# A change to a kernel

A Trainium2 kernel in Tile. Each change is traced through the code before it is run; then its result is given, and at the end why.

## The inputs

The reference program's inputs, by name, type and shape:

~~~text
x: float32 [4, 512, 288]
cond_1152: float32 [4, 288]
L0_cond_P: float32 [288, 64]
L0_cond_W: float32 [2016, 288]
L0_cond_b: float32 [2016]
L1_cond_W_qkv: float32 [288, 864]
L1_cond_b_qkv: float32 [864]
L1_cond_W_proj: float32 [288, 288]
L1_cond_b_proj: float32 [288]
L1_cond_W_fc1: float32 [288, 1152]
L1_cond_b_fc1: float32 [1152]
L1_cond_W_fc2: float32 [1152, 288]
L1_cond_b_fc2: float32 [288]
L1_cond_W_ada: float32 [288, 1728]
L1_cond_b_ada: float32 [1728]
L2_cond_w_qkv: float32 [288, 864]
L2_cond_b_qkv: float32 [864]
L2_cond_w_proj: float32 [288, 288]
L2_cond_b_proj: float32 [288]
L2_cond_qn_g: float32 [18]
L2_cond_qn_b: float32 [18]
L2_cond_kn_g: float32 [18]
L2_cond_kn_b: float32 [18]
L2_cond_w1: float32 [288, 1152]
L2_cond_b1: float32 [1152]
L2_cond_w2: float32 [1152, 288]
L2_cond_b2: float32 [288]
L2_cond_w_ada: float32 [288, 1728]
L2_cond_b_ada: float32 [1728]
L3_cond_w_adaln: float32 [288, 1728]
L3_cond_b_adaln: float32 [1728]
L3_cond_w_qkv: float32 [288, 864]
L3_cond_b_qkv: float32 [864]
L3_cond_w_proj: float32 [288, 288]
L3_cond_b_proj: float32 [288]
L3_cond_w_gate: float32 [288, 4]
L3_cond_w1: float32 [4, 288, 1152]
L3_cond_b1: float32 [4, 1152]
L3_cond_w2: float32 [4, 1152, 288]
L3_cond_b2: float32 [4, 288]
~~~

## The kernel

This version passes the check below. Parts that the changes do not touch are left out, as marked.

~~~python
import itertools
from contextlib import ExitStack
import concourse.bass as bass
import concourse.tile as tile
from concourse import mybir
from concourse._compat import with_exitstack
from concourse.masks import make_identity
F32 = mybir.dt.float32
AF = mybir.ActivationFunctionType
ALU = mybir.AluOpType
AX = mybir.AxisListType
PSUM = bass.MemoryType.PSUM
B, T, C = 4, 512, 288
NT = 4
KC, KP = 3, 96
KW, TAIL, STRIPS = 2, 32, 3
H, HD, HS = 16, 18, 32
VS = HD + 1
NG = 4
HP = 7
QP = HP * HD
QK = 2 * C
NQ = -(-QK // QP)
NO = -(-C // QP)
LO = C - (NO - 1) * QP
FF = 1152
NF = FF // 128
NE = 4
D = 64
NSK = D * (D - 1) // 2
SQUARINGS = 16
ORDER = 10
SCALE = HD ** -0.5
DIAG = 1e-30
@with_exitstack
def cond_seq_kernel(ctx: ExitStack, tc: tile.TileContext, a: dict, out: bass.AP):
    nc = tc.nc
    pinned = [False]
    class InOrder:
        def __init__(self, engine):
            self.engine = engine
        def __getattr__(self, name):
            f = getattr(self.engine, name)
            def call(*args, **kw):
                ins = f(*args, **kw)
                return tc.keep_in_program_order(ins) if pinned[0] else ins
            return call
    vector, scalar = InOrder(nc.vector), InOrder(nc.scalar)
    matmul, transpose = InOrder(nc.tensor).matmul, InOrder(nc.tensor).transpose
    dma = nc.sync.dma_start
    ctx.enter_context(nc.allow_non_contiguous_dma(reason="small vectors and padded heads"))
# ... lines 52 to 58 stand in the diff
        return ps.tile([128, 2, 512], F32, tag="big", name=name)
    def pacc(name):
        return ps.tile([128, 512], F32, tag="acc", name=name, bufs=1)
    def row(v):
        return v.rearrange("(o n) -> o n", o=1)
    P_in = const.tile([KP, KC, D], F32, name="P_in")
    dma(P_in, a["L0_cond_P"].rearrange("(k p) d -> p k d", p=KP))
    cond = const.tile([B, C], F32, name="cond")
    nc.scalar.dma_start(cond, a["cond_1152"])
    x = []
    for b in range(B):
        xb = const.tile([128, NT, C], F32, name=f"x{b}")
        nc.scalar.dma_start(xb, a["x"][b].rearrange("(p j) c -> p j c", j=NT))
        x.append(xb)
    ident = const.tile([128, 128], F32, name="ident")
    make_identity(nc, ident)
    ones = const.tile([1, 128], F32, name="ones")
    nc.gpsimd.memset(ones, 1.0)
    eps6 = const.tile([128, 1], F32, name="eps6")
# ... lines 78 to 93 stand in the diff
        nc.gpsimd.affine_select(
# ... lines 95 to 101 stand in the diff
        return slice(i * TAIL, (i + 1) * TAIL)
    WA, WM = [], []
    def load(t, src):
        tc.keep_in_program_order(dma(t, src))
    def load_features(t, src):
        load(t[:, 0:KW, :], src[0:KW * 128].rearrange("(k p) n -> p k n", p=128))
        for i in range(STRIPS):
            load(t[strip(i), KW, :], src[KW * 128:])
    def load_attn(l, w_qkv, b_qkv, w_proj, b_proj):
        w_qkv, b_qkv, w_proj, b_proj = a[w_qkv], a[b_qkv], a[w_proj], a[b_proj]
        wqk = wattn.tile([128, KW + 1, QK], F32, tag="wqk", name=f"wqk{l}")
        load_features(wqk, w_qkv[:, 0:QK])
        wv = wattn.tile([128, KW + 1, C], F32, tag="wv", name=f"wv{l}")
        load_features(wv, w_qkv[:, QK:])
        brow = wattn.tile([1, QK], F32, tag="brow", name=f"brow{l}", bufs=1)
        load(brow, row(b_qkv[0:QK]))
        wp = wattn.tile([QP, NO, C], F32, tag="wp", name=f"wp{l}")
        nc.gpsimd.memset(wp[0:64, NO - 1, :], 0.0)
        bv = wattn.tile([QP, NO, 64], F32, tag="bv", name=f"bv{l}", bufs=1)
        nc.gpsimd.memset(bv, 0.0)
        for t, src in ((wp, w_proj), (bv[:, :, LO:LO + 1], b_qkv[QK:].rearrange("(n o) -> n o", o=1))):
            load(t[:, 0:NO - 1, :], src[0:(NO - 1) * QP].rearrange("(m p) n -> p m n", p=QP))
            load(t[0:LO, NO - 1, :], src[(NO - 1) * QP:])
        load(wp[LO:LO + 1, NO - 1, :], row(b_proj))
        return wqk, wv, wp, brow, bv
    def to_columns(name, r):
        p = pmm(f"p_{name}")
        for m in range(NQ):
# ... lines 130 to 152 stand in the diff
            r = slice(0, QP if m < NO - 1 else LO)
# ... lines 154 to 159 stand in the diff
        pool = pool or wmlp
        t1 = pool.tile([128, KW + 1, FF], F32, tag="w1", name=f"w1_{l}")
        load_features(t1, w1)
        t4 = pool.tile([128, NF], F32, tag="b1", name=f"b1_{l}")
        load(t4, b1.rearrange("(f p) -> p f", p=128))
# ... lines 165 to 170 stand in the diff
    nc.gpsimd.memset(scT[KP:KP + 1, KC - 1, :], 1.0)
    pt = pmm("p_sc")
    for k in range(KC):
        transpose(pt[:KP, k * B:(k + 1) * B], sc[:, k * KP:(k + 1) * KP], ident[:B, :B])
    nc.vector.tensor_copy(scT[0:KP].rearrange("p k b -> p (k b)"), pt[:KP, :KC * B])
    modT = []
    grow = const.tile([6 * B, C], F32, name="grow")
    gbias = const.tile([6 * B, C], F32, name="gbias")
# ... lines 179 to 184 stand in the diff
            w = 128 if k < KW else TAIL
            for j in range(NT):
                transpose(p[:w, j * 128:(j + 1) * 128], src[j][:, k * 128:k * 128 + w], ident)
            for i in range(1 if k < KW else strips):
                r = slice(i * TAIL, i * TAIL + w)
                scalar.activation(dst[r, k, :], p[:w, :], AF.Identity, bias=bias[r, k, b:b + 1], scale=scale[r, k, b:b + 1])
            yield
    with tc.tile_pool(name="l0", bufs=1) as l0, tc.tile_pool(name="l0w", bufs=2) as l0w, \
            tc.tile_pool(name="scratch", bufs=1, space=bass.MemoryType.DRAM) as scratch:
        X = l0.tile([D, 2 * D], F32, name="X")
        At = l0.tile([D, C], F32, name="At")
        Wt = l0.tile([D, D], F32, name="Wt")
        pt = pmm("p_G")
        for k in range(KC):
            matmul(pt[:D, :D], P_in[:, k, :], P_in[:, k, :], start=(k == 0), stop=(k == KC - 1))
        nc.vector.scalar_tensor_tensor(X[:, :D], ident[:D, :D], DIAG, pt[:D, :D], ALU.mult, ALU.add)
        nc.vector.tensor_copy(X[:, D:], ident[:D, :D])
        pt = pmm("p_At")
        for k in range(KC):
            transpose(pt[:D, k * KP:(k + 1) * KP], P_in[:, k, :], ident[:KP, :KP])
        nc.vector.tensor_copy(Wt, pt[:D, :D])
        nc.scalar.copy(At, pt[:D, :C])
        minus = l0.tile([D, D], F32, name="minus")
# ... lines 208 to 215 stand in the diff
        Hs = l0.tile([D, D], F32, name="Hs")
        def to_all(name, i, src):
# ... lines 218 to 301 stand in the diff
                for m in range(4):
                    for h in range(2):
                        r = slice(h * D, (h + 1) * D)
                        matmul(p[r, m * D:(m + 1) * D], left[r, (m + 2) % 4, :], right[r, m, :],
                                         start=True, stop=True)
                return p[:, :4 * D]
# ... lines 308 to 444 stand in the diff
        for j in range(NT):
            while after is not None and (after, j) not in done:
                yield False
            s6 = work.tile([128, 6], F32, tag="s6", name=f"s6_{l}_{part}_{b}_{j}", bufs=4)
            vector.bn_stats(s6, x[b][:, j, :])
            vector.bn_aggr(mv[:, j, :], s6)
            yield True
        r = work.tile([128, 2, NT], F32, tag="rstd", name=f"rstd{l}_{part}_{b}")
        y, t, var = r[:, 0, :], r[:, 1, :], mv[:, :, 1]
        scalar.activation(y, var, AF.Ln, bias=eps6)
        scalar.activation(y, y, AF.Exp, scale=-0.5)
        yield True
        vector.scalar_tensor_tensor(t, var, 1e-6, y, ALU.add, ALU.mult)
        vector.tensor_mul(t, t, y)
        vector.tensor_scalar(t, t, -0.5, 1.5, ALU.mult, ALU.add)
        vector.tensor_mul(y, y, t)
        yield True
        for j in range(NT):
            t = work.tile([128, C], F32, tag="xn", name=f"xn{l}_{part}_{b}_{j}", bufs=8)
            vector.tensor_scalar(t, x[b][:, j, :], mv[:, j, 0:1], y[:, j:j + 1], ALU.subtract, ALU.mult)
            xn.append(t)
            yield True
        XN[l, part, b] = xn
    XN, done = {}, set()
    def layernorm(l, part, b, dst, norm):
        for _ in norm:
            pass
        for _ in to_featT(dst, b, XN.pop((l, part, b)), modT[l][:, 2 * part + 1], modT[l][:, 2 * part], 2 + part):
# ... lines 473 to 478 left out
    def gate(l, part, b):
        p = to_tokens(l, part, b, grow)
        t = work.tile([128, C], F32, tag="gate", name=f"gate{l}_{part}_{b}")
# ... lines 482 to 484 left out
        t = work.tile([128, C], F32, tag="gated", name=f"gated{l}_{part}_{b}_{j}", bufs=3)
        vector.tensor_mul(t, src, g)
        nc.gpsimd.tensor_add(x[b][:, j, :], x[b][:, j, :], t)
    def hidden(pool, tag, bufs, l, b, h, w1, b1, func, between=lambda: None):
        gs = []
        for f0 in range(0, NF, 3):
            p = pbig(f"p_h{l}_{b}_{f0}")
            p = [p[:, 0, :], p[:, 1, :], pmm(f"p_h{l}_{b}_{f0 + 2}")]
            cols = [slice((f0 + i) * 128, (f0 + i + 1) * 128) for i in range(3)]
# ... lines 494 to 498 left out
            for i in range(3):
                f = f0 + i
                if f % 2 == 0:
                    t = pool.tile([128, 2, T], F32, tag=tag, name=f"hid{l}_{b}_{f}", bufs=bufs)
                scalar.activation(t[:, f % 2, :], p[i], func, bias=b1[:, f:f + 1])
                gs.append(t[:, f % 2, :])
            if f0 == 0:
                between()
        return gs
    def mlp_out(l, b, j, gs, w2):
        p = pmm(f"p_y{l}_{b}_{j}")
# ... lines 510 to 557 stand in the diff
            h = hT[0]
            yield from layernorm(l, 0, b, h, norm)
            qd = scratch.tile([2 * H, HD, T], F32, tag="qd", name=f"qd{n}")
            flat = qd.rearrange("h d t -> (h d) t")
            def qk_job(m):
                w = min(QP, QK - m * QP)
                cols = slice(m * QP, m * QP + w)
                p = pmm(f"p_qk{n}_{m}")
                def evict():
# ... lines 567 to 573 stand in the diff
                        scalar.activation(sq, p[0:w], AF.Square, bias=bias)
                        vector.tensor_scalar(t, p[0:w], bias, None, ALU.add)
                        yield 0.0
                        pv = pmm(f"p_var{n}_{m}")
                        matmul(pv[0:w], varsel.rearrange("p h d -> p (h d)")[0:w, 0:w], sq, start=True, stop=True)
                        scalar.activation(rs, pv[0:w], AF.Ln, bias=eps5[0:w])
                        scalar.activation(rs, rs, AF.Exp, scale=-0.5)
                        yield 0.86
                        vector.scalar_tensor_tensor(t, t, gains[0][0:w, m:m + 1], rs, ALU.mult, ALU.mult)
                        nc.gpsimd.tensor_scalar(t, t, gains[1][0:w, m:m + 1], None, ALU.add)
# ... lines 584 to 592 left out
            for i in range(0, len(jobs), 2):
                pair = []
                for job, arg in jobs[i:i + 2]:
                    p, cost, operands, evict = job(arg)
                    for k in range(KW):
                        matmul(p, *operands(k, slice(0, 128)), start=(k == 0), stop=False)
                        yield cost
                    pair.append((p, operands, evict))
                for q, (p, operands, evict) in enumerate(pair):
                    matmul(p, *operands(KW, strip(q)), start=False, stop=True)
                later = [e for e in [evict() for p, operands, evict in pair] if next(e, None) is not None]
                yield 0.95
                for e in later:
                    yield from e
                if i <= NQ - 1 < i + 2:
                    src = qd.rearrange("(s g i) d t -> s i d g t", s=2, i=4)
# ... lines 609 to 615 stand in the diff
            n, g = divmod(G, NG)
            j, hp = divmod(step, 2)
            p = pbig(f"p_s{G}_{step}")
            for i in range(2):
                r = slice((2 * hp + i) * HS, (2 * hp + i + 1) * HS)
                matmul(p[:, i, :], Q[n % 2][r, g, j * 128:(j + 1) * 128], K[n % 2][r, g, :], start=True, stop=True)
            vector.tensor_reduce(M[G % 2][:, j, 2 * hp:2 * hp + 2, HD:HD + 1], p, AX.X, ALU.max)
        def take_maxima(G):
            n, g = divmod(G, NG)
# ... lines 625 to 681 left out
        def mlp(n):
            l, b = divmod(n, B)
            w1, w2, b1 = WM[l]
# ... lines 685 to 720 left out
        def give_values():
# ... lines 722 to 728 left out
            if c == NT - 1:
# ... lines 730 to 732 left out
                if g == 0:
                    S[n] = (scratch.tile([H, T], F32, tag="sd", name=f"sd{n}"),
                            scratch.tile([H, HD, T], F32, tag="od", name=f"od{n}"))
# ... lines 736 to 743 left out
        def first_ready(gens):
            while gens:
                for g in list(gens):
                    did = next(g, None)
                    if did:
                        break
                    if did is None:
                        gens.remove(g)
                yield
        def until_none(gen):
            for cost in gen:
                if cost is None:
# ... lines 756 to 768 stand in the diff
            maxima(*divmod(t, 8))
            if t == 8:
                take_maxima(0)
            next(norm, None)
        for n in range(NB):
            l, b = divmod(n, B)
            last = n and divmod(n - 1, B)
            fill, side, total = [], [], 0.0
            if n == 1 or n == B + 1:
# ... lines 778 to 784 stand in the diff
                total += 15.3 + (4.5 if (n + 1) // B == 1 else 0.0)
            if n:
                inverse = invert(n - 1)
                side.append(at_steps(inverse, "..I..I.....III"))
                fill.append(finish(n - 1, inverse))
                total += 6.4
            if n + 1 < NB:
                fill.append(new)
                total += 5.7
            if n and last[0] < 2:
                norm2 = normalize(last[0], 1, last[1], n - 1)
# ... lines 796 to 807 stand in the diff
                WM.append(load_mlp(1, "L2_cond_w1", "L2_cond_b1", "L2_cond_w2"))
            if n == 2 * B:
                WM.append(expert(0))
        give_values()
# ... lines 812 to 817 stand in the diff
        load_features(wg, a["L3_cond_w_gate"])
        b2e = pool.tile([NE, C], F32, name="b2e")
        load(b2e, a["L3_cond_b2"])
        hT += [pool.tile([128, KW + 1, T], F32, name=f"hT{i}") for i in range(2, B)]
        for b in range(B):
            for _ in layernorm(l, 1, b, hT[b], normalize(l, 1, b)):
                pass
        p = pacc("p_logit")
# ... lines 826 to 893 left out
def kernel(**inputs):
# ... lines 895 to 906 left out
    for i, (shape, dtype) in enumerate(_OUTS):
        dt = _mybir.dt.from_np(_np.dtype(dtype))
        outs.append(nc.dram_tensor(f"out_{i}_dram", shape, dt, kind="ExternalOutput").ap())
# ... lines 910 to 913 left out
~~~

## The check

Each version is built for the chip and then run in the instruction-level simulator with its race detector on. The run must end, and the outputs must be finite and agree with the reference within bounds. A version can fail by a data race, a semaphore race, a deadlock, NaN or inf, wrong values, a read of memory that it has not written, or a refusal by the build. The simulator fills memory that was never written with NaN and refuses most reads of bytes that still belong to an earlier tile. Tile gives a tile its slot at its first write; tiles of one tag take their slots in the order in which the code first writes them, while other ready work may be reordered; a deadlock over slots is found when the kernel is built. The race detector takes semaphore waits and drains, with what follows from them, as order. Queue order serves between TensorE's matmuls and transposes, except in the row-tile case below; on another engine it does not order a compute instruction's write after an earlier compute instruction's read, whatever the distance. It also counts as data races, when nothing orders them, two engines on one PSUM bank and 32-partition quadrant, reads included; two matmuls from different row tiles of one tiling mode into one bank and quadrant; and two Pool instructions in which different Q7 cores both read or both write the same 16 partitions, the cores being counted from each operand's start partition. A wait on an engine's compute instruction covers its earlier compute instructions. Most reads of SBUF or PSUM bytes last written under another tensor's name are refused, padding included.

## Change 1, to the kernel above

~~~diff
--- before.py
+++ after.py
@@ -52,7 +52,11 @@
     const = ctx.enter_context(tc.tile_pool(name="const", bufs=1))
     wattn = ctx.enter_context(tc.tile_pool(name="wattn", bufs=2))
     wmlp = ctx.enter_context(tc.tile_pool(name="wmlp", bufs=1))
+    work = ctx.enter_context(tc.tile_pool(name="work", bufs=2))
+    mods = ctx.enter_context(tc.tile_pool(name="mods", bufs=1))
     ps = ctx.enter_context(tc.tile_pool(name="ps", bufs=2, space=PSUM))
+    blocks = ctx.enter_context(ExitStack())
+    fixed = blocks.enter_context(tc.tile_pool(name="fixed", bufs=1))
     def pmm(name):
         return ps.tile([128, 512], F32, tag="mm", name=name, bufs=3)
     def pbig(name):
@@ -78,16 +82,6 @@
     nc.gpsimd.memset(eps6, 1e-6)
     eps5 = const.tile([128, 1], F32, name="eps5")
     nc.gpsimd.memset(eps5, 1e-5)
-    sumsel = const.tile([128, NG, H], F32, name="sumsel")
-    nc.gpsimd.memset(sumsel, 0.0)
-    for g in range(NG):
-        nc.gpsimd.affine_select(
-            out=sumsel[:, g, 4 * g:4 * g + 4], in_=sumsel[:, g, 4 * g:4 * g + 4],
-            compare_op=ALU.not_equal, fill=1.0, base=-HD,
-            pattern=[[-HS, 4]], channel_multiplier=1,
-        )
-    ones18 = const.tile([128, 1], F32, name="ones18")
-    nc.vector.tensor_reduce(ones18, sumsel[:, 0, 0:4], AX.X, ALU.add)
     varsel = const.tile([QP, HP, HD], F32, name="varsel")
     nc.gpsimd.memset(varsel, 1.0 / HD)
     for base, mult in ((0, 1), (HD - 1, -1)):
@@ -95,7 +89,13 @@
             out=varsel, in_=varsel, compare_op=ALU.is_ge, fill=0.0, base=base,
             pattern=[[-mult * HD, HP], [0, HD]], channel_multiplier=mult,
         )
+    scol = const.tile([QP, NQ], F32, name="scol")
+    nc.gpsimd.memset(scol, 1.0)
+    nc.gpsimd.memset(scol[:, 0:C // QP], SCALE)
+    nc.gpsimd.memset(scol[0:C % QP, C // QP:C // QP + 1], SCALE)
     hT = [const.tile([128, KW + 1, T], F32, name=f"hT{i}") for i in range(2)]
+    def two_rows(t, c0, c1, w):
+        return bass.AP(tensor=t.tensor, offset=t.offset + c0, ap=[[c1 - c0, 2], [t.ap[0][0], t.shape[0]], [1, w]])
     def kk(k):
         return KP + 1 if k == KC - 1 else KP
     def strip(i):
@@ -130,23 +130,20 @@
             w = min(QP, QK - m * QP)
             matmul(p[0:w, m:m + 1], r[:, m * QP:m * QP + w], ones[:, 0:1], start=True, stop=True)
         t = const.tile([QP, NQ], F32, name=name)
+        nc.gpsimd.memset(t, 0.0)
         scalar.copy(t[:, 0:NQ - 1], p[0:QP, 0:NQ - 1])
         scalar.copy(t[0:w, NQ - 1:NQ], p[0:w, NQ - 1:NQ])
         return t
-    def prepare_attn(l):
-        wqk, wv, wp, brow, bv = WA[l]
+    def center_heads(l):
+        wqk, brow = WA[l][0], WA[l][3]
         parts = wqk[:, 0:KW, :], wqk[0:STRIPS * TAIL, KW:, :]
-        if l == 1:
-            for i, t in enumerate([w.rearrange("p k (h d) -> p (k h) d", d=HD) for w in parts]
-                                  + [brow.rearrange("p (h d) -> p h d", d=HD)]):
-                m = wattn.tile([t.shape[0], t.shape[1], 1], F32, tag=f"wmean{i}", name=f"wmean{i}", bufs=1)
-                nc.vector.tensor_reduce(m, t, AX.X, ALU.add)
-                nc.gpsimd.tensor_scalar_mul(m, m, -1.0 / HD)
-                nc.gpsimd.tensor_add(t, t, m.to_broadcast(list(t.shape)))
-        else:
-            for t in (*(w[:, :, 0:C] for w in parts), brow[:, 0:C]):
-                nc.gpsimd.tensor_scalar_mul(t, t, SCALE)
-    def prepare_attn2(l):
+        for i, t in enumerate([w.rearrange("p k (h d) -> p (k h) d", d=HD) for w in parts]
+                              + [brow.rearrange("p (h d) -> p h d", d=HD)]):
+            m = wattn.tile([t.shape[0], t.shape[1], 1], F32, tag=f"wmean{i}", name=f"wmean{i}", bufs=1)
+            nc.vector.tensor_reduce(m, t, AX.X, ALU.add)
+            nc.gpsimd.tensor_scalar_mul(m, m, -1.0 / HD)
+            nc.gpsimd.tensor_add(t, t, m.to_broadcast(list(t.shape)))
+    def prepare_biases(l):
         wqk, wv, wp, brow, bv = WA[l]
         p = pmm(f"p_bv{l}")
         for m in range(NO):
@@ -154,6 +151,8 @@
             matmul(p[0:64, :C], bv[r, m, :], wp[r, m, :], start=(m == 0), stop=(m == NO - 1))
         vector.tensor_add(wp[0:64, NO - 1, :], wp[0:64, NO - 1, :], p[0:64, :C])
         QB[l] = to_columns(f"qkb{l}", brow)
+        if l != 1:
+            vector.tensor_mul(QB[l], QB[l], scol)
     QB = {}
     def load_mlp(l, w1, b1, w2, pool=None):
         w1, b1, w2 = (a[v] if isinstance(v, str) else v for v in (w1, b1, w2))
@@ -165,6 +164,34 @@
         t2 = pool.tile([128, NF, C], F32, tag="w2", name=f"w2_{l}")
         load(t2, w2.rearrange("(f p) n -> p f n", p=128))
         return t1, t2, t4
+    Q = [fixed.tile([128, NG, T], F32, name=f"Q{i}") for i in range(2)]
+    K = [fixed.tile([128, NG, T], F32, name=f"K{i}") for i in range(2)]
+    VW = [fixed.tile([128, NT, VS * H + HS - VS], F32, name=f"V{i}") for i in range(2)]
+    V = [t[:, :, 0:VS * H].rearrange("p j (h r) -> p j h r", r=VS) for t in VW]
+    M = [fixed.tile([128, NT, 4, HS], F32, name=f"M{i}") for i in range(2)]
+    oc = fixed.tile([QP, NO, T], F32, name="oc")
+    rows = ctx.enter_context(tc.tile_pool(name="rows", bufs=1, space=bass.MemoryType.DRAM))
+    zero_row = rows.tile([4, NG * T], F32, name="zero_row")
+    one_row = rows.tile([4, NG * T], F32, name="one_row")
+    def clear():
+        for t in M:
+            nc.gpsimd.memset(t, 0.0)
+        nc.gpsimd.memset(oc[0:64, NO - 1, :], 1.0)
+        dma(one_row.rearrange("a (b t) -> (a b) t", t=T), oc[0:16, NO - 1, :])
+        for i in range(2):
+            for t in (Q[i], K[i]):
+                t = t.rearrange("p g t -> p (g t)")
+                scalar.activation(t, ident[:, 0:1].to_broadcast([128, NG * T]), AF.Copy, scale=0.0)
+                yield
+            if i == 0:
+                dma(zero_row, Q[0][0:4].rearrange("p g t -> p (g t)"))
+            dma(K[i].rearrange("(i r) g t -> i r (g t)", r=HS)[:, HD], one_row)
+        for i in range(2):
+            scalar.activation(VW[i].rearrange("p j n -> p (j n)"),
+                              ident[:, 0:1].to_broadcast([128, NT * VW[i].shape[-1]]), AF.Copy, scale=0.0)
+            for j in range(NT):
+                nc.gpsimd.memset(V[i][:, j, :, HD:VS], 1.0)
+            yield
     sc = const.tile([B, C], F32, name="sc")
     nc.scalar.activation(sc, cond, AF.Silu)
     scT = const.tile([KP + 1, KC, B], F32, name="scT")
@@ -179,6 +206,55 @@
     nc.gpsimd.memset(gbias, 0.0)
     for l, name in enumerate(("L1_cond_b_fc2", "L2_cond_b2")):
         nc.scalar.dma_start(gbias[(2 * l + 1) * B:(2 * l + 2) * B, :], row(a[name]).to_broadcast([B, C]))
+    md = mods.tile([128, C], F32, name="md")
+    nc.gpsimd.memset(md, 0.0)
+    was = {}
+    def load_ada(n):
+        w, bias = (("L1_cond_W_ada", "L1_cond_b_ada"), ("L2_cond_w_ada", "L2_cond_b_ada"),
+                   ("L3_cond_w_adaln", "L3_cond_b_adaln"))[n // 2]
+        wa = was[n] = borrow(n % 2, f"wa{n}", KP + 1, 3 * KC * C).rearrange("p (k n) -> p k n", k=KC)
+        cols = slice(n % 2 * 3 * C, (n % 2 + 1) * 3 * C)
+        load(wa[0:KP], a[w][:, cols].rearrange("(k p) n -> p k n", p=KP))
+        load(wa[KP:KP + 1, KC - 1, :], row(a[bias][cols]))
+    def borrow(i, name, p, n):
+        shape, tag = (([128, KW + 1, FF], "w1"), ([128, NF, C], "w2"))[i]
+        t = wmlp.tile(shape, F32, tag=tag, name=name)
+        return t.rearrange("p k n -> p (k n)")[0:p, 0:n]
+    def modulations(ns):
+        for n in ns:
+            l, half = divmod(n, 2)
+            if half == 0:
+                mt = mts[l] = const.tile([128, 4, KW + 1, B], F32, name=f"modT{l}")
+                nc.gpsimd.memset(mt, 0.0)
+            gr = mods.tile([B, C], F32, tag="gr", name=f"gr{n}")
+            p = pmm(f"p_mod{n}")
+            for k in range(KC):
+                for s in range(3):
+                    matmul(p[s * 32:s * 32 + B, :C], scT[0:kk(k), k, :],
+                           was[n][0:kk(k), k, s * C:(s + 1) * C], start=(k == 0), stop=(k == KC - 1))
+                yield 0.5
+            for s in range(2):
+                q = (2 * half + s) * 32
+                scalar.copy(md[q:q + B], p[s * 32:s * 32 + B, :C])
+            scalar.copy(gr, p[64:64 + B, :C])
+            dma(grow[(n * B):(n + 1) * B, :], gr)
+            if n + 2 < 6:
+                load_ada(n + 2)
+            if half:
+                pt = pmm(f"p_modT{l}")
+                for k in range(KW + 1):
+                    w = 128 if k < KW else TAIL
+                    transpose(pt[:w, k * 128:(k + 1) * 128], md[:, k * 128:k * 128 + w], ident)
+                    for i in range(1 if k < KW else STRIPS):
+                        scalar.copy(mts[l][i * TAIL:i * TAIL + w, :, k, :],
+                                    pt[:w, k * 128:(k + 1) * 128].rearrange("p (s r) -> p s r", r=32)[:, :, :B])
+                for s in (1, 3):
+                    nc.gpsimd.tensor_scalar_add(mts[l][:, s], mts[l][:, s], 1.0)
+                modT.append(mts[l])
+                yield 0.6
+    mts = {}
+    def preload():
+        tc.keep_in_program_order(nc.scalar.preload_act_table_set("natural_log_exp_and_others"))
     def to_featT(dst, b, src, scale, bias, strips):
         for k in range(KW + 1):
             p = pmm(f"p_t{b}_{k}")
@@ -208,8 +284,6 @@
         nc.gpsimd.memset(minus, -1.0)
         nc.gpsimd.affine_select(out=minus, in_=minus, compare_op=ALU.is_gt, fill=0.0, base=0,
                                 pattern=[[-1, D]], channel_multiplier=1)
-        U = l0.tile([KP, KC, D], F32, name="U")
-        QT = l0.tile([D, C], F32, name="QT")
         Fm = l0.tile([D, D], F32, name="Fm")
         Nm = l0.tile([D, D], F32, name="Nm")
         Rh = l0.tile([D, D], F32, name="Rh")
@@ -218,84 +292,85 @@
             p = pbig(name)[:D, 0, :src.shape[-1]]
             matmul(p, ident[:D, i:i + 1].to_broadcast([D, D]), src, start=True, stop=True)
             return p
-        dve = tc.keep_in_program_order
         def gram_step(i):
             bc = to_all(f"g_bc{i}", i, X[:, i:i + D + 1])
             rn = l0w.tile([D, 1], F32, tag="rn", name=f"rn{i}")
-            dve(nc.vector.reciprocal(rn, bc[:, 0:1]))
-            dve(nc.vector.scalar_tensor_tensor(Fm[:, i:i + 1], X[:, i:i + 1], rn, minus[:, i:i + 1],
-                                               ALU.mult, ALU.mult))
-            dve(nc.vector.scalar_tensor_tensor(X[:, i + 1:i + D + 1], bc[:, 1:], Fm[:, i:i + 1],
-                                               X[:, i + 1:i + D + 1], ALU.mult, ALU.add))
-            nc.scalar.activation(Nm[:, i:i + 1], bc[:, 0:1], AF.Sqrt, scale=0.25)
+            vector.reciprocal(rn, bc[:, 0:1])
+            vector.scalar_tensor_tensor(Fm[:, i:i + 1], X[:, i:i + 1], rn, minus[:, i:i + 1], ALU.mult, ALU.mult)
+            vector.scalar_tensor_tensor(X[:, i + 1:i + D + 1], bc[:, 1:], Fm[:, i:i + 1],
+                                        X[:, i + 1:i + D + 1], ALU.mult, ALU.add)
+            scalar.activation(Nm[:, i:i + 1], bc[:, 0:1], AF.Sqrt, scale=0.25)
             nc.gpsimd.tensor_mul(Rh[:, i:i + 1], Fm[:, i:i + 1], Nm[:, i:i + 1])
-        def sign_step(i):
-            bc = to_all(f"w_bc{i}", i, Wt[:, i:])
+        def sign_step(i, bc):
             h = Hs[:, i:i + 1]
-            dve(nc.vector.tensor_scalar(h, bc[:, 0:1], 0.0, 0.5, ALU.is_lt, ALU.subtract))
+            vector.tensor_scalar(h, bc[:, 0:1], 0.0, 0.5, ALU.is_lt, ALU.subtract)
             if i == D - 1:
                 return
             st = l0w.tile([D, 4], F32, tag="st", name=f"st{i}")
             den, rec, num, c = (st[:, n:n + 1] for n in range(4))
-            dve(nc.vector.tensor_scalar(den, bc[:, 0:1], h, Nm[:, i:i + 1], ALU.mult, ALU.subtract))
-            dve(nc.vector.scalar_tensor_tensor(num, Wt[:, i:i + 1], h, Rh[:, i:i + 1], ALU.mult, ALU.add))
-            dve(nc.vector.reciprocal(rec, den))
-            dve(nc.vector.scalar_tensor_tensor(c, num, rec, minus[:, i:i + 1], ALU.mult, ALU.mult))
-            dve(nc.vector.scalar_tensor_tensor(Wt[:, i + 1:], bc[:, 1:], c, Wt[:, i + 1:], ALU.mult, ALU.add))
+            nc.gpsimd.scalar_tensor_tensor(num, Wt[:, i:i + 1], h, Rh[:, i:i + 1], ALU.mult, ALU.add)
+            vector.tensor_scalar(den, bc[:, 0:1], h, Nm[:, i:i + 1], ALU.mult, ALU.subtract)
+            vector.reciprocal(rec, den)
+            vector.scalar_tensor_tensor(c, num, rec, minus[:, i:i + 1], ALU.mult, ALU.mult)
+            vector.scalar_tensor_tensor(Wt[:, i + 1:], bc[:, 1:], c, Wt[:, i + 1:], ALU.mult, ALU.add)
         def skew_and_exp():
-            yield
-            WT = l0.tile([KP + 1, KC, NSK + 1], F32, name="WT")
-            nc.gpsimd.memset(WT[:, :, 0:1], 0.0)
-            dma(WT[KP:KP + 1, KC - 1, 1:], row(a["L0_cond_b"]))
+            WT = [borrow(0, "WT0", KP, NSK + 1), borrow(1, "WT1", KP, NSK + 1),
+                  l0.tile([KP + 1, NSK + 1], F32, name="WT2")]
+            for t in WT:
+                nc.gpsimd.memset(t[:, 0:1], 0.0)
+            dma(WT[KC - 1][KP:KP + 1, 1:], row(a["L0_cond_b"]))
             wrows = a["L0_cond_W"].rearrange("(g t p) c -> g p t c", t=4, p=126)
+            wrs = []
             for g in range(4):
                 wr = l0w.tile([126, 4, C], F32, tag="wr", name=f"wr{g}")
-                dma(wr, wrows[g])
+                load(wr, wrows[g])
+                wrs.append(wr)
+            while column[0] < 3:
+                yield
+            for g in range(4):
                 for k in range(KC):
                     p = pmm(f"p_WT{g}_{k}")
                     for t in range(4):
-                        transpose(p[:KP, t * 126:(t + 1) * 126], wr[:, t, k * KP:(k + 1) * KP],
-                                            ident[:126, :126])
-                    nc.scalar.copy(WT[0:KP, k, 1 + g * 504:1 + (g + 1) * 504], p[:KP, :504])
-                    yield
+                        transpose(p[:KP, t * 126:(t + 1) * 126], wrs[g][:, t, k * KP:(k + 1) * KP], ident[:126, :126])
+                    scalar.copy(WT[k][0:KP, 1 + g * 504:1 + (g + 1) * 504], p[:KP, :504])
                     yield
             pv = pmm("p_v")
             for k in range(KC):
                 for q in range(4):
                     matmul(pv[q * 32:q * 32 + B, :504], scT[0:kk(k), k, :],
-                                     WT[0:kk(k), k, 1 + q * 504:1 + (q + 1) * 504], start=(k == 0), stop=(k == KC - 1))
+                           WT[k][0:kk(k), 1 + q * 504:1 + (q + 1) * 504], start=(k == 0), stop=(k == KC - 1))
+                yield
             vs = l0.tile([128, 504], F32, name="vs")
             vd = scratch.tile([B, NSK + 8], F32, name="vd")
             for q in range(4):
                 r = slice(q * 32, q * 32 + B)
-                nc.scalar.copy(vs[r, :], pv[r, :504])
-                dma(vd[:, 1 + q * 504:1 + (q + 1) * 504], vs[r, :])
-            yield
-            up = l0.tile([128, 2, D], F32, name="up")
+                scalar.copy(vs[r, :], pv[r, :504])
+                load(vd[:, 1 + q * 504:1 + (q + 1) * 504], vs[r, :])
+            up = l0.tile([D, B, D], F32, name="up")
             nc.gpsimd.memset(up, 0.0)
-            for i in range(D - 1):
-                c0 = i * (D - 1) - i * (i - 1) // 2 - i
+            for i in range(0, D, 2):
+                c0, c1 = (r * (D - 1) - r * (r - 1) // 2 - r for r in (i, i + 1))
                 j0 = 1 if i == 0 else 0
-                (nc.scalar.dma_start if i % 4 == 3 else dma)(
-                    up.rearrange("(h i) n j -> h i n j", h=2)[:, i, :, j0:],
-                    vd[:, c0 + j0:c0 + D].rearrange("(n h) j -> h n j", h=2))
+                w = D - j0
+                (nc.scalar.dma_start if i % 8 == 6 else dma)(
+                    up[i:i + 2, :, j0:], two_rows(vd, c0 + j0, c1 + j0, w))
+            load_ada(0)
+            load_ada(1)
+            nc.gpsimd.affine_select(out=up, in_=up, compare_op=ALU.is_gt, fill=0.0, base=0,
+                                    pattern=[[0, B], [1, D]], channel_multiplier=-1)
+            while column[0] < 34:
+                yield
+            pt = pmm("p_up")
+            for b in range(B):
+                matmul(pt[:D, b * D:(b + 1) * D], up[:, b, :], ident[:D, :D], start=True, stop=True)
+            S = l0.tile([128, 4, D], F32, name="S")
+            Sf = S.rearrange("i m j -> i (m j)")
             for h in range(2):
                 r = slice(h * D, (h + 1) * D)
-                nc.gpsimd.affine_select(out=up[r], in_=up[r], compare_op=ALU.is_gt, fill=0.0, base=0,
-                                        pattern=[[0, 2], [1, D]], channel_multiplier=-1)
-            for _ in range(2 * 20 - 1):
-                yield
-            pt = pmm("p_up")
-            for n in range(2):
-                for h in range(2):
-                    r = slice(h * D, (h + 1) * D)
-                    matmul(pt[r, n * D:(n + 1) * D], up[r, n, :], ident[r, r], start=True, stop=True)
-            yield
-            S = l0.tile([128, 4, D], F32, name="S")
-            Sf = S.rearrange("i m j -> i (m j)")
-            dve(nc.vector.tensor_sub(Sf[:, :2 * D], up.rearrange("i n j -> i (n j)"), pt[:, :2 * D]))
-            dve(nc.vector.tensor_scalar_mul(Sf[:, 2 * D:], Sf[:, :2 * D], -(0.5 ** SQUARINGS)))
-            dve(nc.vector.tensor_scalar_mul(Sf[:, :2 * D], Sf[:, :2 * D], 0.5 ** SQUARINGS))
+                vector.tensor_sub(S[r, 0:2, :], up.rearrange("i (n h) j -> i h n j", h=2)[:, h],
+                                  pt[:D, :B * D].rearrange("i (n h j) -> i h n j", h=2, j=D)[:, h])
+            vector.tensor_scalar_mul(Sf[:, 2 * D:], Sf[:, :2 * D], -(0.5 ** SQUARINGS))
+            vector.tensor_scalar_mul(Sf[:, :2 * D], Sf[:, :2 * D], 0.5 ** SQUARINGS)
             yield
             def products(name, left, right):
                 p = pacc(name)
@@ -308,137 +383,104 @@
             E = S
             for n in range(ORDER, 1, -1):
                 p = products(f"p_ser{n}", S, E)
+                E = l0w.tile([128, 4, D], F32, tag="E", name=f"ser{n}")
                 yield
-                E = l0w.tile([128, 4, D], F32, tag="E", name=f"ser{n}")
-                dve(nc.vector.scalar_tensor_tensor(E.rearrange("i m j -> i (m j)"), p, 1.0 / n, Sf,
-                                                   ALU.mult, ALU.add))
-                yield
+                vector.scalar_tensor_tensor(E.rearrange("i m j -> i (m j)"), p, 1.0 / n, Sf, ALU.mult, ALU.add)
             for n in range(SQUARINGS):
                 p = products(f"p_sq{n}", E, E)
+                E2 = l0w.tile([128, 4, D], F32, tag="E", name=f"sq{n}")
                 yield
-                E2 = l0w.tile([128, 4, D], F32, tag="E", name=f"sq{n}")
-                dve(nc.vector.scalar_tensor_tensor(E2.rearrange("i m j -> i (m j)"), E.rearrange("i m j -> i (m j)"),
-                                                   2.0, p, ALU.mult, ALU.add))
+                vector.scalar_tensor_tensor(E2.rearrange("i m j -> i (m j)"), E.rearrange("i m j -> i (m j)"),
+                                            2.0, p, ALU.mult, ALU.add)
                 E = E2
-                yield
             Eb = l0.tile([D, B, D], F32, name="Eb")
             for b in range(B):
-                nc.scalar.copy(Eb[:, b, :], E[(b % 2) * D:(b % 2 + 1) * D, 2 + b // 2, :])
+                scalar.copy(Eb[:, b, :], E[(b % 2) * D:(b % 2 + 1) * D, 2 + b // 2, :])
             Rm.append(Eb)
-        def modulations():
-            md = l0.tile([128, C], F32, name="md")
-            nc.gpsimd.memset(md, 0.0)
-            was = {}
-            def load(n):
-                w, bias = (("L1_cond_W_ada", "L1_cond_b_ada"), ("L2_cond_w_ada", "L2_cond_b_ada"),
-                           ("L3_cond_w_adaln", "L3_cond_b_adaln"))[n // 2]
-                wa = was[n] = l0w.tile([KP + 1, KC, 3 * C], F32, tag="wa", name=f"wa{n}", bufs=2)
-                cols = slice(n % 2 * 3 * C, (n % 2 + 1) * 3 * C)
-                nc.scalar.dma_start(wa[0:KP], a[w][:, cols].rearrange("(k p) n -> p k n", p=KP))
-                nc.scalar.dma_start(wa[KP:KP + 1, KC - 1, :], row(a[bias][cols]))
+        zP = hT[1][:, 0:2, :]
+        XD, Es = hT[1][0:D, KW, 0:D], hT[1][0:D, KW, D:5 * D].rearrange("p (b d) -> p b d", b=B)
+        rnorm = hT[1][0:D, KW, 5 * D:5 * D + 1]
+        QT = mods.tile([D, C], F32, name="QT")
+        def project_P():
             for n in range(2):
-                load(n)
-            yield
-            for n in range(6):
-                l, half = divmod(n, 2)
-                if half == 0:
-                    mt = const.tile([128, 4, KW + 1, B], F32, name=f"modT{l}")
-                    nc.gpsimd.memset(mt, 0.0)
-                    gr = l0w.tile([B, 2, C], F32, tag="gr", name=f"gr{l}", bufs=1)
-                p = pmm(f"p_mod{n}")
+                xT = []
+                for b in (2 * n, 2 * n + 1):
+                    t = wattn.tile([128, KW + 1, QK], F32, tag="wqk", name=f"xT{b}")
+                    t = t.rearrange("p k n -> p (k n)")[0:KP, 0:KC * T].rearrange("p (k n) -> p k n", k=KC)
+                    xT.append(t)
+                    for k in range(KC):
+                        p = pmm(f"p_t{b}_{k}")
+                        for j in range(NT):
+                            transpose(p[:KP, j * 128:(j + 1) * 128], x[b][:, j, k * KP:(k + 1) * KP], ident)
+                        scalar.copy(t[:, k, :], p[:KP, :])
+                        yield
+                p = pmm(f"p_zP{n}")
                 for k in range(KC):
-                    for s in range(3):
-                        matmul(p[s * 32:s * 32 + B, :C], scT[0:kk(k), k, :],
-                                         was[n][0:kk(k), k, s * C:(s + 1) * C], start=(k == 0), stop=(k == KC - 1))
-                for s in range(2):
-                    q = (2 * half + s) * 32
-                    nc.scalar.copy(md[q:q + B], p[s * 32:s * 32 + B, :C])
-                nc.scalar.copy(gr[:, half, :], p[64:64 + B, :C])
-                dma(grow[(n * B):(n + 1) * B, :], gr[:, half, :])
+                    for h in range(2):
+                        matmul(p[h * D:(h + 1) * D, :], P_in[:, k, :], xT[h][:, k, :],
+                               start=(k == 0), stop=(k == KC - 1))
+                    yield
+                scalar.copy(zP[:, n, :], p)
+        def biases():
+            while column[0] < D - 3:
                 yield
-                if n + 2 < 6:
-                    load(n + 2)
-                yield
-                if half:
-                    pt = pmm(f"p_modT{l}")
-                    for k in range(KW + 1):
-                        w = 128 if k < KW else TAIL
-                        transpose(pt[:w, k * 128:(k + 1) * 128], md[:, k * 128:k * 128 + w], ident)
-                        for i in range(1 if k < KW else STRIPS):
-                            nc.scalar.copy(mt[i * TAIL:i * TAIL + w, :, k, :],
-                                           pt[:w, k * 128:(k + 1) * 128].rearrange("p (s r) -> p s r", r=32)[:, :, :B])
-                    for s in (1, 3):
-                        nc.gpsimd.tensor_scalar_add(mt[:, s], mt[:, s], 1.0)
-                    modT.append(mt)
-                yield
-        def featT():
-            for b in range(B):
-                t = l0.tile([KP, KC, T], F32, name=f"xT{b}")
-                xT.append(t)
-                for k in range(KC):
-                    p = pmm(f"p_t{b}_{k}")
-                    for j in range(NT):
-                        transpose(p[:KP, j * 128:(j + 1) * 128], x[b][:, j, k * KP:(k + 1) * KP], ident)
-                    scalar.copy(t[:, k, :], p[:KP, :])
-                    yield
-        Rm, xT = [], []
-        main, side = skew_and_exp(), itertools.chain(featT(), modulations())
+            prepare_biases(0)
+        Rm, column = [], [0]
+        pinned[0] = True
+        main, fills, side = skew_and_exp(), clear(), itertools.chain(project_P(), modulations(range(2)), biases())
         gram_step(0)
         for i in range(D):
+            column[0] = i
             if i + 1 < D:
                 gram_step(i + 1)
+            bc = to_all(f"w_bc{i}", i, Wt[:, i:])
             next(main, None)
-            sign_step(i)
-            next(main, None)
-            next(side, None)
-            if i == 40:
+            sign_step(i, bc)
+            next(fills, None)
+            if i >= 6 and (i < 15 or i >= 18):
+                next(side, None)
+            if i == 20:
                 WA.append(load_attn(0, "L1_cond_W_qkv", "L1_cond_b_qkv", "L1_cond_W_proj", "L1_cond_b_proj"))
-                WM.append(load_mlp(0, "L1_cond_W_fc1", "L1_cond_b_fc1", "L1_cond_W_fc2"))
         for _ in main:
             pass
         for _ in side:
             pass
-        E = Rm[0]
-        dg = l0.tile([D, 4], F32, name="dg")
-        norm, rnorm, sign4 = (dg[:, n:n + 1] for n in range(3))
+        preload()
+        dg = l0.tile([D, 2], F32, name="dg")
+        norm, sign4 = dg[:, 0:1], dg[:, 1:2]
         junk = l0.tile([D, D], F32, name="junk")
-        nc.vector.scalar_tensor_tensor(junk, Nm, 2.0, ident[:D, :D], ALU.mult, ALU.mult, accum_out=norm)
-        nc.vector.reciprocal(rnorm, norm)
         pt = pmm("p_E")
         transpose(pt[:D, :D], X[:, D:], ident[:D, :D])
         Em = l0.tile([D, D], F32, name="Em")
-        nc.scalar.copy(Em, pt[:D, :D])
+        scalar.copy(Em, pt[:D, :D])
+        vector.scalar_tensor_tensor(junk, Nm, 2.0, ident[:D, :D], ALU.mult, ALU.mult, accum_out=norm)
+        vector.reciprocal(rnorm, norm)
+        vector.scalar_tensor_tensor(junk, Hs, 4.0, ident[:D, :D], ALU.mult, ALU.mult, accum_out=sign4)
+        vector.scalar_tensor_tensor(Es, Rm[0], sign4,
+                                    Hs.rearrange("p (o d) -> p o d", o=1).to_broadcast([D, B, D]), ALU.mult, ALU.mult)
         pt = pmm("p_Q")
         matmul(pt[:D, :C], Em, At, start=True, stop=True)
-        nc.vector.tensor_scalar_mul(QT, pt[:D, :C], rnorm)
-        pt = pmm("p_U")
-        for k in range(KC):
-            transpose(pt[:KP, k * D:(k + 1) * D], QT[:, k * KP:(k + 1) * KP], ident[:D, :D])
-        nc.scalar.copy(U.rearrange("p k d -> p (k d)"), pt[:KP, :KC * D])
-        z = []
-        for b in range(B):
-            p = pmm(f"p_z{b}")
-            for k in range(KC):
-                matmul(p[:D, :], U[:, k, :], xT[b][:, k, :], start=(k == 0), stop=(k == KC - 1))
-            t = l0.tile([D, T], F32, name=f"z{b}")
-            nc.scalar.copy(t, p[:D, :])
-            z.append(t)
-        nc.vector.scalar_tensor_tensor(junk, Hs, 4.0, ident[:D, :D], ALU.mult, ALU.mult, accum_out=sign4)
-        Es = l0.tile([D, B, D], F32, name="Es")
-        nc.vector.scalar_tensor_tensor(Es, E, sign4,
-                                       Hs.rearrange("p (o d) -> p o d", o=1).to_broadcast([D, B, D]),
-                                       ALU.mult, ALU.mult)
-        for b in range(B):
-            p = pmm(f"p_RU{b}")
-            matmul(p[:D, :C], Es[:, b, :], QT, start=True, stop=True)
-            t = l0w.tile([D, C], F32, tag="RU", name=f"RU{b}")
-            nc.scalar.copy(t, p[:D, :C])
-            for j in range(NT):
-                p = pmm(f"p_xr{b}_{j}")
-                matmul(p[:, :C], z[b][:, j * 128:(j + 1) * 128], t, start=True, stop=True)
-                nc.vector.tensor_add(x[b][:, j, :], p[:, :C], x[b][:, j, :])
+        vector.tensor_scalar_mul(QT, pt[:D, :C], rnorm)
+        scalar.copy(XD, X[:, D:])
+    def rotate(b):
+        n, h = divmod(b, 2)
+        r = slice(h * D, (h + 1) * D)
+        p = pmm(f"p_RU{b}")
+        matmul(p[:D, :C], Es[:, b, :], QT, start=True, stop=True)
+        t = work.tile([128, C], F32, tag="gated", name=f"RU{b}", bufs=3)
+        scalar.mul(t[:D], p[:D, :C], rnorm)
+        yield
+        p = pmm(f"p_EU{b}")
+        matmul(p[r, :C], XD, t[:D], start=True, stop=True)
+        t = work.tile([128, C], F32, tag="gate", name=f"EU{b}")
+        scalar.copy(t[r], p[r, :C])
+        yield
+        for j in range(NT):
+            p = pmm(f"p_xr{b}_{j}")
+            matmul(p[:, :C], zP[r, n, j * 128:(j + 1) * 128], t[r], start=True, stop=True)
+            vector.tensor_add(x[b][:, j, :], p[:, :C], x[b][:, j, :])
+            yield
     NB, LOOK = 3 * B, 10
-    work = ctx.enter_context(tc.tile_pool(name="work", bufs=2))
     def normalize(l, part, b, after=None):
         xn = []
         mv = work.tile([128, NT, 2], F32, tag="mv", name=f"mv{l}_{part}_{b}")
@@ -510,48 +552,22 @@
         for f in range(NF):
             matmul(p[:, :C], gs[f][:, j * 128:(j + 1) * 128], w2[:, f, :], start=(f == 0), stop=(f == NF - 1))
         return p[:, :C]
-    def preload():
-        tc.keep_in_program_order(nc.scalar.preload_act_table_set("natural_log_exp_and_others"))
     def expert(e, pool=None):
         return load_mlp(f"e{e}", a["L3_cond_w1"][e], a["L3_cond_b1"][e], a["L3_cond_w2"][e], pool=pool)
     with tc.tile_pool(name="attn", bufs=2) as at, \
             tc.tile_pool(name="sums", bufs=2, space=bass.MemoryType.DRAM) as scratch:
         gains = []
-        for n, name in enumerate(("n_g", "n_b")):
-            r = at.tile([1, 2, HD], F32, tag="r18", name=f"r{name}")
-            for s, w in enumerate(("L2_cond_q", "L2_cond_k")):
-                load(r[:, s, :], row(a[w + name]))
-            nc.gpsimd.tensor_scalar_mul(r[:, 0, :], r[:, 0, :], SCALE)
-            t = at.tile([128, 2, T], F32, tag="e", name=f"rr{name}", bufs=6)[0:1].rearrange("p s n -> p (s n)")[:, 0:QK]
-            for s in range(2):
-                nc.gpsimd.tensor_copy(t[:, s * C:(s + 1) * C].rearrange("p (h d) -> p h d", d=HD),
-                                      r[:, s:s + 1, :].to_broadcast([1, H, HD]))
-            gains.append(to_columns(f"q{name}", t))
-        Q, K = [], []
-        for i in range(2):
-            t = at.tile([128, NG, T], F32, name=f"Q{i}", tag=f"Q{i}", bufs=1)
-            nc.gpsimd.memset(t, 0.0)
-            Q.append(t)
-            t = at.tile([128, NG, T], F32, name=f"K{i}", tag=f"K{i}", bufs=1)
-            nc.gpsimd.memset(t, 0.0)
-            nc.gpsimd.tensor_scalar_add(t, t, ones18)
-            K.append(t)
-        zero = scratch.tile([4, NG * T], F32, name="zero", tag="zero", bufs=1)
-        dma(zero, Q[0][0:4].rearrange("p g t -> p (g t)"))
-        V, VW, M = [], [], []
-        for i in range(2):
-            t = at.tile([128, NT, VS * H + HS - VS], F32, name=f"V{i}", tag=f"V{i}", bufs=1)
-            nc.gpsimd.memset(t.rearrange("p j n -> p (j n)"), 0.0)
-            v = t[:, :, 0:VS * H].rearrange("p j (h r) -> p j h r", r=VS)
-            for j in range(NT):
-                nc.gpsimd.memset(v[:, j, :, HD:VS], 1.0)
-            V.append(v)
-            VW.append(t)
-            t = at.tile([128, NT, 4, HS], F32, name=f"M{i}", tag=f"M{i}", bufs=1)
-            nc.gpsimd.memset(t, 0.0)
-            M.append(t)
-        oc = at.tile([QP, NO, T], F32, name="oc", tag="oc", bufs=1)
-        nc.gpsimd.memset(oc[0:64, NO - 1, :], 1.0)
+        def head_norms():
+            for n, name in enumerate(("n_g", "n_b")):
+                r = at.tile([1, 2, HD], F32, tag="r18", name=f"r{name}")
+                for s, w in enumerate(("L2_cond_q", "L2_cond_k")):
+                    load(r[:, s, :], row(a[w + name]))
+                nc.gpsimd.tensor_scalar_mul(r[:, 0, :], r[:, 0, :], SCALE)
+                t = at.tile([128, 2, T], F32, tag="e", name=f"rr{name}", bufs=6)[0:1].rearrange("p s n -> p (s n)")[:, 0:QK]
+                for s in range(2):
+                    nc.gpsimd.tensor_copy(t[:, s * C:(s + 1) * C].rearrange("p (h d) -> p h d", d=HD),
+                                          r[:, s:s + 1, :].to_broadcast([1, H, HD]))
+                gains.append(to_columns(f"q{name}", t))
         def project(n, norm):
             l, b = divmod(n, B)
             wqk, wv = WA[l][:2]
@@ -567,7 +583,7 @@
                     bias = QB[l][0:w, m:m + 1]
                     t = at.tile([QP, T], F32, tag="stage", name=f"stage{n}_{m}", bufs=3)[0:w]
                     if l != 1:
-                        scalar.activation(t, p[0:w], AF.Identity, bias=bias)
+                        scalar.activation(t, p[0:w], AF.Identity, bias=bias, scale=scol[0:w, m:m + 1])
                     else:
                         tmp = at.tile([128, 2, T], F32, tag="e", name=f"tmp{n}_{m}", bufs=6)
                         sq, rs = tmp[0:w, 0, :], tmp[0:w, 1, :]
@@ -609,7 +625,7 @@
                     for s, t in enumerate((Q[n % 2], K[n % 2])):
                         for q in range(4):
                             dma(t[q * HS:q * HS + HD], src[s, q])
-                    dma(Q[n % 2].rearrange("(i r) g t -> i r (g t)", r=HS)[:, HD], zero)
+                    dma(Q[n % 2].rearrange("(i r) g t -> i r (g t)", r=HS)[:, HD], zero_row)
                     there.add(n)
                     yield None
         def maxima(G, step):
@@ -756,13 +772,16 @@
                     return
                 yield cost
         E, ready, PO, S, there = [], [], [None], {}, set()
-        prepare_attn(0)
-        nc.gpsimd.tensor_mul(gbias, gbias, grow)
-        pinned[0] = True
-        preload()
-        prepare_attn2(0)
-        first = project(0, normalize(0, 0, 0))
+        for _ in rotate(0):
+            pass
+        norm = normalize(0, 0, 0)
+        for _ in norm:
+            pass
+        rest = itertools.chain(*(rotate(b) for b in range(1, B)))
+        first = project(0, norm)
         for _ in first:
+            next(rest, None)
+        for _ in rest:
             pass
         norm = normalize(0, 0, 1)
         for t in range(LOOK):
@@ -778,7 +797,8 @@
                 WA.append(load_attn(l + 1, *(("L2_cond_w_qkv", "L2_cond_b_qkv", "L2_cond_w_proj", "L2_cond_b_proj"),
                                              ("L3_cond_w_qkv", "L3_cond_b_qkv", "L3_cond_w_proj", "L3_cond_b_proj"))[l]))
             if n == 2 or n == B + 2:
-                prepare_attn(l + 1)
+                if l == 0:
+                    center_heads(1)
             if n + 1 < NB:
                 new = project(n + 1, norm)
                 fill.append(until_none(new))
@@ -796,12 +816,20 @@
                 side.append(norm2)
                 fill.append(layernorm(last[0], 1, last[1], hT[1], norm2))
                 total += 1.8
+            if n == 0:
+                fill.append(modulations(range(2, 6)))
+                total += 7.2
             if n + 2 < NB:
                 norm = normalize((n + 2) // B, 0, (n + 2) % B)
                 side.append(norm)
             attend(n, itertools.chain(*fill), total, first_ready(side))
             if n == 2 or n == B + 2:
-                prepare_attn2(l + 1)
+                prepare_biases(l + 1)
+                if l == 0:
+                    head_norms()
+            if n == 0:
+                WM.append(load_mlp(0, "L1_cond_W_fc1", "L1_cond_b_fc1", "L1_cond_W_fc2"))
+                nc.gpsimd.tensor_mul(gbias, gbias, grow)
             if 1 <= n <= 2 * B:
                 mlp(n - 1)
             if n == B:
@@ -812,6 +840,7 @@
         for _ in finish(NB - 1, invert(NB - 1)):
             pass
         pinned[0] = False
+    blocks.close()
     l, n16 = 2, B * NT
     with tc.tile_pool(name="moe", bufs=1) as pool, tc.tile_pool(name="moe2", bufs=2) as pool2:
         wg = pool.tile([128, KW + 1, NE], F32, name="wg")
~~~

### Trace

1. Hunks in order.
- Pools: `work` and `mods` are opened early, and `fixed` goes under a closable `blocks` stack. `sumsel` and `ones18` go, `scol` [126, 5] arrives, and `two_rows` builds a DRAM access pattern by hand.
- `to_columns` memsets its tile. `prepare_attn` becomes `center_heads`, and `SCALE` moves to the eviction through `scol`.
- `Q`, `K`, `VW`, `M`, `oc` move to `fixed`. `zero_row` and `one_row` are DRAM rows, filled in `clear()`.
- `load_ada` and `borrow` take slots of `wmlp` tags `w1` and `w2`. `modulations` becomes global.
- The l0 phase pins its engines, splits `WT` over borrowed tiles, loads all four `wr` first, and writes `up` in row pairs.
- `featT` gives way to `project_P`, whose `xT` tiles take `wattn` tag `wqk`. `load_attn(0)` moves from column 40 to column 20.
- `rotate(b)` replaces the tail. `head_norms`, the MLP load and `gbias` move into the block loop. `blocks.close()` precedes the MoE pool.

2. Space, since the growth is large. With 32-byte padding the printed tiles give: const 42,816; wattn 38,272; wmlp 28,864; work 15,232; mods 3,456; fixed 53,184. That is 181,824 bytes. The l0 pool adds 16,928 (X 512, At 1,152, WT2 8,096, vs 2,016 and the rest). l0w adds 11,392 (two `wr` 9,216, two `E` 2,048, `rn` and `st` 128). The total is 210,144. The Trainium skill's SBUF page gives about 208 KiB usable. The printed l0 phase fits by about 2,700 bytes. The attn phase has tags in omitted lines, so its total cannot be formed.

3. `two_rows`. Does it reach unwritten bytes of `vd`? `vd[:, 1:2017]` is written by the four `load(vd[...])`.
- i=0: c0=0, c1=62, j0=1, w=63. The rows start at 1 and 63, so column 0 of `vd` is never read.
- i=30: c0 = 1890-435-30 = 1425, c1 = 1953-465-31 = 1457, w=64, inside the row.
- i=62: c0 = 3906-1891-62 = 1953 and c1 = 3969-1953-63 = 1953. The step is 0 and the read is 1953..2016, the last written element.

A repeated source is allowed by the skill's DMA page ("A source may repeat"). Row 63 of `up` receives real values, but the `affine_select` with `j - i > 0` zeroes it. It closes.

4. `wr` tiles: four are loaded before any transpose, with two buffers. wr2 waits for the transposes of wr0. Those need only wr0, `ident`, a PSUM slot and, in their copies, `WT[k]`. None needs wr2, and the PE takes g=0 first. No cycle.

5. `w1`/`w2` borrowing, one buffer each: WT0, wa0, wa2, wa4, then `w1_0`. WT0 is last read in the `pv` matmuls. `main` waits at columns 0..2, yields 12 transpose groups at 3..14, `pv` at 15..17, and resumes at 18 into `load_ada(0)`. Each wa is read by its modulation before `load_ada(n + 2)` in the code. `load_mlp(0)` comes after `attend(0, ...)`, which is given `modulations(range(2, 6))`. The order is consistent in the printed lines.

6. `wqk` borrowing: `wattn` has `bufs=2`, and `wqk` has no override, so the tag has two slots. The tiles of this tag are xT0..xT3 and then wqk0, wqk1, wqk2. Is `wqk0` first written after all four xT? Trips of `side`: `if i >= 6 and (i < 15 or i >= 18): next(side, None)`.
- Advances 1..9 happen at i=6..14. `project_P` with n=0 yields three times for xT0, three for xT1, and three in `for k in range(KC)` of the matmuls. That is exactly nine.
- i=15, 16, 17 make no advance.
- Advance 10 at i=18 runs `scalar.copy(zP[:, 0, :], p)` and xT2 k=0. Advance 11 at i=19 is xT2 k=1. Advance 12 at i=20 is xT2 k=2, which ends at its `yield`.
- Still at i=20, after that advance, `if i == 20: WA.append(load_attn(0, ...))` runs. It creates `wqk0` and writes it at once by `load_features(wqk, w_qkv[:, 0:QK])`.
- Advance 13 at i=21 creates xT3 and first writes it by `scalar.copy(t[:, k, :], p[:KP, :])`.

The first-write order in the tag is therefore xT0, xT1, xT2, wqk0, xT3.

7. Slots by hand. xT0 takes slot 0 and xT1 slot 1. Both are released after the n=0 matmuls. xT2 takes one of them and wqk0 the other. Both slots are then held, and xT3 needs one.
- Can xT2 be released first? Its last reads are `matmul(p[h * D:(h + 1) * D, :], P_in[:, k, :], xT[h][:, k, :], ...)` for n=1, h=0, k=0..2. The pinned PE order is (k0,h0), (k0,h1), (k1,h0) and so on. (k0,h1) reads xT3, so the later reads of xT2 stand behind a matmul that needs xT3.
- Can wqk0 be released first? Its readers are the layer-0 projections `project(n, ...)` for b=0..3. Those for b=2 and b=3 need x[2] and x[3] after `rotate`, which reads `zP[r, 1, ...]`, the product that needs xT3. The projections also lie later on the pinned PE.

Each release depends on xT3, and xT3 depends on a release. This is a cycle.

8. Could reordering avoid it by placing xT3 ahead of wqk0? Tiles of one tag are first written in code order, so wqk0 precedes xT3. Could xT3 reuse xT1's slot? That slot goes to wqk0, the next first write in the tag. The cycle does not depend on timing. The earlier position, column 40, would lie after advance 18 (i=26), but the printed line says 20.

9. Remaining places.
- `clear()`: `fills` is advanced once per column and has six yields, so it ends inside the loop. `one_row` is read from `oc[0:16, NO - 1, :]` after its memset to 1.0, and Tile orders that dependency. `zero_row` follows Q0's clearing.
- `zP`, `XD`, `Es` and `rnorm` live in `hT[1]` under its own name. `rotate` reads partitions `r` of both `zP` and `t`, so operand rows match. `XD` and `t[:D]` both start at 0.
- `scol` and QB: `scale*p + scale*bias` equals the old scaled weights and bias.
- The GpSimd `scalar_tensor_tensor` for `num` has SBUF operands only (`Wt`, `h`, `Rh`), so the no-PSUM rule holds.

10. Weighing. The pattern reads, the borrowed MLP slots and the new operands close on the printed code, and the l0 space sum fits narrowly. The `wqk` tag does not close: with nine plus three advances by column 20, `load_attn(0)` takes the second slot between xT2 and xT3, which are needed together. It holds on every schedule and would be met while the kernel is built. The forecast is a deadlock over slots.

Verdict before the run: it deadlocks (chance of passing: 4 in 100).

### Result

The version was refused by the build.

~~~text
ValueError: I-204: Engine Pool is invalid for TensorScalarPtr instruction. Must be DVE. A scalar_tensor_tensor runs only on the Vector engine (DVE), and the compiler refuses the program. Use nc.vector.scalar_tensor_tensor
  line 940, in kernel: cond_seq_kernel(tc, args, *outs)
  line 438, in cond_seq_kernel: sign_step(i, bc)
  line 311, in sign_step: nc.gpsimd.scalar_tensor_tensor(num, Wt[:, i:i + 1], h, Rh[:, i:i + 1], ALU.mult, ALU.add)
~~~

## Trying a fix

The build refuses `nc.gpsimd.scalar_tensor_tensor(num, ...)` at line 311, reached from `sign_step(i, bc)` at line 438: engine Pool is invalid for TensorScalarPtr, which must run on DVE. The change moved `num` off the Vector engine. Every other printed `scalar_tensor_tensor` uses `vector`; this one must too, pinned like its neighbours. The refusal also stops the build before the separate slot cycle of steps 6 and 7 can show. `side` makes nine trips at columns 6..14 and trips 10..12 at 18..20, so `wqk0` is written between `xT2` and `xT3`, whose products need both in two slots. `xT3` is first written at column 21 and the last product of the pair is issued at 26. `load_attn(0)` must come after that trip, still far ahead of `prepare_biases(0)` at column 61.

~~~diff
--- before.py
+++ after.py
@@ -309,5 +309,5 @@
             st = l0w.tile([D, 4], F32, tag="st", name=f"st{i}")
             den, rec, num, c = (st[:, n:n + 1] for n in range(4))
-            nc.gpsimd.scalar_tensor_tensor(num, Wt[:, i:i + 1], h, Rh[:, i:i + 1], ALU.mult, ALU.add)
+            vector.scalar_tensor_tensor(num, Wt[:, i:i + 1], h, Rh[:, i:i + 1], ALU.mult, ALU.add)
             vector.tensor_scalar(den, bc[:, 0:1], h, Nm[:, i:i + 1], ALU.mult, ALU.subtract)
             vector.reciprocal(rec, den)
@@ -440,5 +440,5 @@
             if i >= 6 and (i < 15 or i >= 18):
                 next(side, None)
-            if i == 20:
+            if i == 26:
                 WA.append(load_attn(0, "L1_cond_W_qkv", "L1_cond_b_qkv", "L1_cond_W_proj", "L1_cond_b_proj"))
         for _ in main:
~~~

The Vector engine accepts the instruction, its operands stay in SBUF, and Tile orders it after `h` and Rh. With column 26, `xT2` and `xT3` hold the two slots, their products release them, and `wqk0` follows. Neither line adds memory. The attn space total and the order of pinned work in left-out lines remain open, as does the hand-built pattern of `two_rows`; a pass is more likely than not. Chance of passing: 72 in 100.

The patched version passed the check.

The patch cures the refusal: `num` keeps its value. The pass does not prove the slot cycle, since column 20 was never run with `num` on Vector; the patched version was not run on a chip. It gives up the Pool placement of `num` and six columns of lead for `load_attn(0)`. "Every other printed `scalar_tensor_tensor` uses `vector`" is wrong: the first into `X` uses `nc.vector`. "This one must too" overstates: `nc.gpsimd.tensor_scalar` with scalars `h` and `Rh[:, i:i + 1]` is a likely alternative. "`load_attn(0)` must come after that trip" is also stricter than the slots ask: `wqk0` has only to be first written after `xT3`, because the products then release a slot without waiting for `wqk0`. Column 21, after its trip of `side`, is likely enough; it was not run.

## Why change 1 failed

The deciding rule comes from the build's message: a `scalar_tensor_tensor` runs only on the Vector engine, whatever memory its operands lie in. Before the change the line read `dve(nc.vector.scalar_tensor_tensor(num, ...))`, so it was already on the engine that has the instruction, and `dve` kept it in program order.

On a chip. The build refuses this version, so no program exists and nothing reaches a chip.

The trace in hindsight. Step 9 went wrong. It closed "The GpSimd `scalar_tensor_tensor` for `num` has SBUF operands only (`Wt`, `h`, `Rh`), so the no-PSUM rule holds". It tested the memory and assumed that the engine accepts the instruction. The printed code gave a hint: the other printed calls of this instruction are on `vector` or `nc.vector`, while Pool gets `tensor_scalar`, `tensor_add` and `tensor_mul`. The diff moved just this one.

Step 10 ranked the slot deadlock first, though a refusal while the instruction is traced precedes any scheduling. The count in steps 6 and 7 holds: advance 12 falls at i=20, and xT3 is first written at i=21. That deadlock was not run, but it is likely real. The patched version does not have it: by i=26, advances 13 to 18 have issued xT3 and all of the n=1 matmuls before `wqk0` is written.

Step 2 also miscounts, without effect on the result. `KW` is 2, so `KW + 1` is 3 planes, but its sums for const, wattn and wmlp come out only with 4. With 3 they are 38,528, 31,232 and 24,256 bytes. The l0 phase then totals 194,208 bytes and leaves about 18,600 spare, so it does not fit "narrowly", as step 10 repeats.

To carry over. When a change moves an instruction to another engine, check that the engine accepts that instruction at all, not only that its operands lie in memory the engine reaches. A `scalar_tensor_tensor` is refused on Pool. When its second tensor is one column, a `tensor_scalar` with two [P, 1] scalars computes the same value.
